# FFN stages: single-buffered mixed operands and a reordered per-round schedule across the Vector, Scalar, GpSimd and Tensor engines

A Trainium2 kernel in raw Bass, reviewed for correctness before it was run.

## The reference

~~~python
import numpy as np
import jax
import jax.numpy as jnp
def _softmax(x, axis=-1):
    return jax.nn.softmax(x, axis=axis)
def _gelu(x):
    return jax.nn.gelu(x, approximate=True)
def _silu(x):
    return jax.nn.silu(x)
def _sigmoid(x):
    return jax.nn.sigmoid(x)
def _layernorm(x, axis=-1, eps=1e-05):
    m = jnp.mean(x, axis=axis, keepdims=True)
    v = jnp.var(x, axis=axis, keepdims=True)
    return (x - m) / jnp.sqrt(v + eps)
def _scatter_add(tgt, idx, src, axis=0):
    return tgt.at[idx].add(src)
def _segment_sum(src, seg, n):
    return jax.ops.segment_sum(src, seg, n)
kernel_name = 'mk_macaron_d1_jaxref_r4_b3d023'
def setup_inputs(seed: int=0):
    np.random.seed(seed)
    _w = jnp.asarray
    def _L0_attn_setup():
        import jax, jax.numpy as jnp
        import numpy as np
        DIM = 256
        N_QUAT = DIM // 4
        LN_EPS = 1e-05
        NORM_EPS = 1e-12
        def quat_mul(q1, q2):
            r1, i1, j1, k1 = (q1[..., 0], q1[..., 1], q1[..., 2], q1[..., 3])
            r2, i2, j2, k2 = (q2[..., 0], q2[..., 1], q2[..., 2], q2[..., 3])
            r = r1 * r2 - i1 * i2 - j1 * j2 - k1 * k2
            i = r1 * i2 + i1 * r2 + j1 * k2 - k1 * j2
            j = r1 * j2 - i1 * k2 + j1 * r2 + k1 * i2
            k = r1 * k2 + i1 * j2 - j1 * i2 + k1 * r2
            return jnp.stack([r, i, j, k], axis=-1)
        def quat_conj(q):
            return q * jnp.array([1.0, -1.0, -1.0, -1.0], dtype=q.dtype)
        key = jax.random.key(seed)
        ks = jax.random.split(key, 7)
        B, L, D = (4, 1024, DIM)
        s = 1.0 / np.sqrt(D)
        return {'x': jax.random.normal(ks[0], (B, L, D), dtype=jnp.float32), 'Wk': jax.random.normal(ks[1], (D, D), dtype=jnp.float32) * s, 'bk': jnp.zeros((D,), dtype=jnp.float32), 'Wv': jax.random.normal(ks[2], (D, D), dtype=jnp.float32) * s, 'bv': jnp.zeros((D,), dtype=jnp.float32), 'ln_g': jnp.ones((D,), dtype=jnp.float32), 'ln_b': jnp.zeros((D,), dtype=jnp.float32), 'Wo': jax.random.normal(ks[3], (D, D), dtype=jnp.float32) * s, 'bo': jnp.zeros((D,), dtype=jnp.float32)}
    _L0_attn_in = _L0_attn_setup()
    def _L0_ffn_setup():
        import jax, jax.numpy as jnp
        import numpy as np
        DIM = 256
        def _reference_tuple_inner(x, W_r, W_k, W_v, mu_r, mu_k):
            B, T, C = x.shape
            x_prev = jnp.concatenate([jnp.zeros((B, 1, C), x.dtype), x[:, :-1, :]], axis=1)
            xr = mu_r * x + (1.0 - mu_r) * x_prev
            xk = mu_k * x + (1.0 - mu_k) * x_prev
            r = jax.nn.sigmoid(jnp.einsum('btc,dc->btd', xr, W_r))
            k = jnp.einsum('btc,dc->btd', xk, W_k)
            k_act = jnp.square(jax.nn.relu(k))
            out = r * jnp.einsum('btc,dc->btd', k_act, W_v)
            new_state = x[:, -1, :]
            return (out, new_state)
        key = jax.random.key(seed)
        ks = jax.random.split(key, 6)
        B, T, C = (8, 512, DIM)
        x = jax.random.normal(ks[0], (B, T, C), dtype=jnp.float32)
        s = 1.0 / np.sqrt(C)
        W_r = jax.random.uniform(ks[1], (C, C), jnp.float32, -s, s)
        W_k = jax.random.uniform(ks[2], (C, C), jnp.float32, -s, s)
        W_v = jax.random.uniform(ks[3], (C, C), jnp.float32, -s, s)
        mu_r = jax.random.uniform(ks[4], (C,), jnp.float32)
        mu_k = jax.random.uniform(ks[5], (C,), jnp.float32)
        return {'x': x, 'W_r': W_r, 'W_k': W_k, 'W_v': W_v, 'mu_r': mu_r, 'mu_k': mu_k}
    _L0_ffn_in = _L0_ffn_setup()
    _d = {'L0_attn_x': _L0_attn_in['x'], 'L0_attn_Wk': _L0_attn_in['Wk'], 'L0_attn_bk': _L0_attn_in['bk'], 'L0_attn_Wv': _L0_attn_in['Wv'], 'L0_attn_bv': _L0_attn_in['bv'], 'L0_attn_ln_g': _L0_attn_in['ln_g'], 'L0_attn_ln_b': _L0_attn_in['ln_b'], 'L0_attn_Wo': _L0_attn_in['Wo'], 'L0_attn_bo': _L0_attn_in['bo'], 'L0_ffn_W_r': _L0_ffn_in['W_r'], 'L0_ffn_W_k': _L0_ffn_in['W_k'], 'L0_ffn_W_v': _L0_ffn_in['W_v'], 'L0_ffn_mu_r': _L0_ffn_in['mu_r'], 'L0_ffn_mu_k': _L0_ffn_in['mu_k']}
    _x0 = _d['L0_attn_x']
    _d['L0_attn_x'] = jax.random.normal(jax.random.fold_in(jax.random.key(seed), 1), (2, 4096, 256), dtype=_x0.dtype)
    del _x0
    return _d
def reference(L0_attn_x, L0_attn_Wk, L0_attn_bk, L0_attn_Wv, L0_attn_bv, L0_attn_ln_g, L0_attn_ln_b, L0_attn_Wo, L0_attn_bo, L0_ffn_W_r, L0_ffn_W_k, L0_ffn_W_v, L0_ffn_mu_r, L0_ffn_mu_k):
    def _L0_attn_ref(x, Wk, bk, Wv, bv, ln_g, ln_b, Wo, bo):
        import jax, jax.numpy as jnp
        import numpy as np
        DIM = 256
        N_QUAT = DIM // 4
        LN_EPS = 1e-05
        NORM_EPS = 1e-12
        def quat_mul(q1, q2):
            r1, i1, j1, k1 = (q1[..., 0], q1[..., 1], q1[..., 2], q1[..., 3])
            r2, i2, j2, k2 = (q2[..., 0], q2[..., 1], q2[..., 2], q2[..., 3])
            r = r1 * r2 - i1 * i2 - j1 * j2 - k1 * k2
            i = r1 * i2 + i1 * r2 + j1 * k2 - k1 * j2
            j = r1 * j2 - i1 * k2 + j1 * r2 + k1 * i2
            k = r1 * k2 + i1 * j2 - j1 * i2 + k1 * r2
            return jnp.stack([r, i, j, k], axis=-1)
        def quat_conj(q):
            return q * jnp.array([1.0, -1.0, -1.0, -1.0], dtype=q.dtype)
        B, L, D = x.shape
        keys = (x @ Wk.T + bk).reshape(B, L, N_QUAT, 4)
        knorm = jnp.linalg.norm(keys, axis=-1, keepdims=True)
        keys = keys / jnp.maximum(knorm, NORM_EPS)
        values = (x @ Wv.T + bv).reshape(B, L, N_QUAT, 4)
        bound = quat_mul(values, keys)
        memory = jnp.cumsum(bound, axis=1)
        retrieved = quat_mul(memory, quat_conj(keys)).reshape(B, L, D)
        positions = jnp.arange(1, L + 1, dtype=x.dtype)
        retrieved = retrieved / jnp.sqrt(positions)[None, :, None]
        mu = jnp.mean(retrieved, axis=-1, keepdims=True)
        var = jnp.var(retrieved, axis=-1, keepdims=True)
        normed = (retrieved - mu) / jnp.sqrt(var + LN_EPS) * ln_g + ln_b
        return x + (normed @ Wo.T + bo)
    def _L0_ffn_ref(x, W_r, W_k, W_v, mu_r, mu_k):
        import jax, jax.numpy as jnp
        import numpy as np
        DIM = 256
        def _reference_tuple_inner(x, W_r, W_k, W_v, mu_r, mu_k):
            B, T, C = x.shape
            x_prev = jnp.concatenate([jnp.zeros((B, 1, C), x.dtype), x[:, :-1, :]], axis=1)
            xr = mu_r * x + (1.0 - mu_r) * x_prev
            xk = mu_k * x + (1.0 - mu_k) * x_prev
            r = jax.nn.sigmoid(jnp.einsum('btc,dc->btd', xr, W_r))
            k = jnp.einsum('btc,dc->btd', xk, W_k)
            k_act = jnp.square(jax.nn.relu(k))
            out = r * jnp.einsum('btc,dc->btd', k_act, W_v)
            new_state = x[:, -1, :]
            return (out, new_state)
        return _reference_tuple_inner(x, W_r, W_k, W_v, mu_r, mu_k)[0]
    x = L0_attn_x
    x = x + 0.5 * _L0_ffn_ref(_layernorm(x, axis=-1), L0_ffn_W_r, L0_ffn_W_k, L0_ffn_W_v, L0_ffn_mu_r, L0_ffn_mu_k)
    x = x + _L0_attn_ref(_layernorm(x, axis=-1), L0_attn_Wk, L0_attn_bk, L0_attn_Wv, L0_attn_bv, L0_attn_ln_g, L0_attn_ln_b, L0_attn_Wo, L0_attn_bo)
    x = x + 0.5 * _L0_ffn_ref(_layernorm(x, axis=-1), L0_ffn_W_r, L0_ffn_W_k, L0_ffn_W_v, L0_ffn_mu_r, L0_ffn_mu_k)
    return x
_drawn_inputs = setup_inputs
def setup_inputs(seed=0):
    import zlib
    import numpy as np
    out = dict(_drawn_inputs(seed))
    spreads = {'L0_attn_bk': (0.0, 0.1),
     'L0_attn_bv': (0.0, 0.1),
     'L0_attn_ln_g': (1.0, 0.2),
     'L0_attn_ln_b': (0.0, 0.1),
     'L0_attn_bo': (0.0, 0.1)}
    factors = {'L0_ffn_W_r': 4.445, 'L0_ffn_mu_r': 8.0}
    for name, (base, spread) in spreads.items():
        noise = np.random.default_rng([zlib.crc32(name.encode()), seed]).standard_normal(out[name].shape)
        drawn = base * np.exp(spread * noise) if base else spread * noise
        out[name] = jnp.asarray(drawn.astype(out[name].dtype))
    for name, factor in factors.items():
        out[name] = (out[name] * factor).astype(out[name].dtype)
    return out
~~~

## The kernel before

This version passed the check below.

Parts that the change does not touch are left out, as marked.

~~~python
from contextlib import ExitStack
import concourse.bass as bass
from concourse import mybir
F32 = mybir.dt.float32
F32R = mybir.dt.float32r
BF16 = mybir.dt.bfloat16
I32 = mybir.dt.int32
ALU = mybir.AluOpType
ACT = mybir.ActivationFunctionType
P = 128
LN_EPS = 1e-5
NORM_EPS = 1e-12
STAT = 6
def need(engine, semaphore, count):
    if isinstance(count, int) and count <= 0:
        return
    engine.wait_ge(semaphore, count)
def rounds(engine, n, peel, body):
    def has(first, left):
        return lambda b, d: (b + d >= 0 or not first) and b + d < 2 * (left + 1)
    body(0, has(True, peel))
    with engine.Fori(1, n - peel) as j:
        body(j, has(False, peel))
    for left in reversed(range(peel)):
        body(n - 1 - left, has(False, left))
def at(j, b, d):
    return j + (b + d) // 2, (b + d) % 2
def macaron(nc, x, w_kv, w_o, w_r, w_k, w_v, b_kv, b_o, columns, out):
    B, L, D = x.shape
    FC = D // P
    NT = L // P
    Q = D // 4
    CT = 4
    DT = 2
    CW = CT * P
    NJ = NT // CT
    NP = NT // 2
    NS = B * NJ
    MS = B * NP
    assert B == 2 and D == 2 * P and L % CW == 0
    with ExitStack() as ctx:
        def sb(name, shape, dt=F32):
            return ctx.enter_context(nc.sbuf_tensor(name, shape, dt))
        def sem(name):
            return ctx.enter_context(nc.semaphore(name))
        res = sb("res", [P, B * NT * D])
        wkv = sb("wkv", [P, FC, 2 * D])
        wo = sb("wo", [P, FC, D])
        wffn = sb("wffn", [P, 3, FC, D])
        wffn_hi = sb("wffn_hi", [P, 3, FC, D], F32R)
        wffn_lo = sb("wffn_lo", [P, 3, FC, D], F32R)
        cols = sb("cols", [P, 4 * FC])
        mur, muk, lng, lnb = (cols[:, i * FC:(i + 1) * FC] for i in range(4))
        lnb_rows = sb("lnb_rows", [P, FC, P])
        bias = sb("bias", [P, 3 * D])
        bias_rest = sb("bias_rest", [P, 3 * D])
        bias_mid = sb("bias_mid", [P, 3 * D], BF16)
        bias_part = sb("bias_part", [P, 3 * D], BF16)
        bias3 = sb("bias3", [P, 3 * D], BF16)
        ones = sb("ones", [P, P], BF16)
        ident = sb("ident", [P, P])
        upto = sb("upto", [P, P])
        after = sb("after", [P, P])
        zeros = sb("zeros", [P, D])
        pos = sb("pos", [P, NT], I32)
        eps4 = sb("eps4", [P, NP, 4])
        minus_half = sb("minus_half", [P, CT])
        eps_tile = sb("eps_tile", [P, CT])
        spare = sb("spare", [P, 1])
        st = sb("st", [P, 2, CT, STAT])
        mv = sb("mv", [P, 2, CT, 2])
        rstd = sb("rstd", [P, 2, CT])
        shift = sb("shift", [P, 2, CT])
        xn = sb("xn", [P, 2, CT, D])
        xnT = sb("xnT", [P, 2, FC, CW + 1])
        diff = sb("diff", [P, FC, CW])
        xk = sb("xk", [P, 2, FC, CW])
        xk_hi = sb("xk_hi", [P, FC, CW], F32R)
        xk_lo = sb("xk_lo", [P, FC, CW], F32R)
        xr = sb("xr", [P, 2, FC, CW])
        xr_hi = sb("xr_hi", [P, FC, CW], F32R)
        xr_lo = sb("xr_lo", [P, FC, CW], F32R)
        relu_k = sb("relu_k", [P, FC, CW])
        kact = sb("kact", [P, FC, CW])
        kact_hi = sb("kact_hi", [P, FC, CW], F32R)
        kact_lo = sb("kact_lo", [P, FC, CW], F32R)
        gating_buffers = sb("gating_buffers", [P, 2, CT * D])
        gate, gated = (gating_buffers[:, i, :].rearrange("p (t n) -> p t n", n=D) for i in range(2))
        n_st = sb("n_st", [P, 2, 4, STAT])
        n_mv = sb("n_mv", [P, 2, 4, 2])
        n_var = sb("n_var", [P, 2, 4])
        n_std = sb("n_std", [P, 2, 4])
        n_rstd = sb("n_rstd", [P, 2, 4])
        n_shift = sb("n_shift", [P, 2, 4])
        n_gain = sb("n_gain", [P, 2, 2])
        m_xn = sb("m_xn", [P, 2, D])
        m_xnT = sb("m_xnT", [P, FC, 2 * P])
        ksq = sb("ksq", [P, 2, D])
        ksum = sb("ksum", [P, 2, 2 * Q])
        knorm = sb("knorm", [P, 2, Q])
        kinv = sb("kinv", [P, 2, Q])
        khat = sb("khat", [P, 2, 2, D])
        bprod = xn[:, :, :, :].rearrange("p i t (c n) -> p i (t c) n", n=Q)
        rprod = gating_buffers[:, :, :].rearrange("p i (c n) -> p i c n", n=Q)
        bhalf = sb("bhalf", [P, 2, 2, 4, Q])
        rhalf = sb("rhalf", [P, 2, 2, 4, Q])
        bound = kact[:, :, :].rearrange("p b (t n) -> p b t n", n=D)
        ret = sb("ret", [P, 2, 2, D])
        normed = sb("normed", [P, 2, D])
        normedT = sb("normedT", [P, FC, 2 * P])
        bank = [ctx.enter_context(nc.psum_tensor(f"bank{i}", [P, 2, 512], F32)) for i in range(4)]
# ... lines 112 to 133 left out
        FFN_SEMS = ["st_done", "stats_done", "var_done", "rstd_done", "shift_done", "xn_done", "xn_act_done", "T_done", "carry_done", "xnT_done",
                    "diff_done", "xk_done", "xkhi_done", "xklo_done", "xr_done", "xrhi_done", "xrlo_done", "k_done",
                    "relu_done", "kact_done", "kacthi_done", "kactlo_done", "r_done", "gate_done", "v_done", "gated_done",
                    "res_done"]
        ffn_sems = [{n: sem(f"f{i}_{n}") for n in FFN_SEMS} for i in range(2)]
        MEM_SEMS = ["st_done", "mv_done", "var_done", "std_done", "rstd_done", "scales_done", "xn_done", "T_done", "xnT_done",
# ... lines 140 to 205 left out
        def _(sp):
# ... lines 207 to 212 left out
            load_x(1, 0)
            for dst, src in ((wkv[:, :, :], w_kv.rearrange("(f p) n -> p f n", p=P)),
                             (wo[:, :, :], w_o.rearrange("(f p) n -> p f n", p=P)),
                             (bias[:, 0:2 * D], b_kv.partition_broadcast(P)),
                             (bias[:, 2 * D:], b_o.partition_broadcast(P))):
                sp.dma_start(dst, src).then_inc(late_consts_in, 16)
            with sp.Fori(1, NJ) as j:
                for b in range(2):
# ... lines 221 to 230 left out
        def _(dve):
# ... lines 232 to 261 left out
            def ffn(stage):
                e = ffn_sems[stage]
                def stats(j, b):
                    x_ready(dve, stage, b, j)
                    t = tiles(b * NT + j * CT, CT)
                    for i in range(CT):
                        last = nc.vector.bn_stats(st[:, b, i, :], t[:, i, :])
                    last.then_inc(e["st_done"], 1)
                def aggregate(j, b):
                    for i in range(CT):
                        last = nc.vector.bn_aggr(mv[:, b, i, :], st[:, b, i, :])
                    last.then_inc(e["stats_done"], 1)
                def normalize(j, b):
                    s = 2 * j + b
                    dve.wait_ge(e["rstd_done"], s + 1)
                    need(dve, e["T_done"], s - 1)
                    nc.vector.scalar_tensor_tensor(shift[:, b, DT:], mv[:, b, DT:, 0], -1.0, rstd[:, b, DT:],
                                                   ALU.mult, ALU.mult).then_inc(e["shift_done"], 1)
                    t = tiles(b * NT + j * CT, CT)
                    for i in range(DT):
                        last = nc.vector.tensor_scalar(xn[:, b, i, :], t[:, i, :], mv[:, b, i, 0:1], rstd[:, b, i:i + 1],
                                                       ALU.subtract, ALU.mult)
                    last.then_inc(e["xn_done"], 1)
                def difference(j, b):
                    s = 2 * j + b
                    dve.wait_ge(e["xnT_done"], s + 1)
                    need(dve, e["xr_done"], FC * s)
                    nc.vector.tensor_tensor(diff[:, :, :], xnT[:, b, :, 1:CW + 1], xnT[:, b, :, 0:CW],
                                            ALU.subtract).then_inc(e["diff_done"], 1)
                def mix(j, b, f, dst, mu, read, done):
                    s = 2 * j + b
                    dve.wait_ge(e["diff_done"], s + 1)
                    for semaphore in read:
                        need(dve, e[semaphore], s - 1)
                    nc.vector.scalar_tensor_tensor(dst[:, b, f, :], diff[:, f, :], mu[:, f:f + 1], xnT[:, b, f, 0:CW],
                                                   ALU.mult, ALU.add).then_inc(e[done], 1)
                def square_low(j, b, o):
                    s = 2 * j + b
                    dve.wait_ge(e["kacthi_done"], 2 * s + o + 1)
                    nc.vector.tensor_tensor(kact_lo[:, o, :], kact[:, o, :], kact_hi[:, o, :].bitcast(F32),
                                            ALU.subtract).then_inc(e["kactlo_done"], 1)
                def gating(j, b):
                    s = 2 * j + b
                    dve.wait_ge(e["gate_done"], s + 1)
                    dve.wait_ge(e["v_done"], s + 1)
                    need(dve, e["res_done"], s)
                    nc.vector.tensor_tensor(gated, v_tok, gate, ALU.mult).then_inc(e["gated_done"], 1)
                def mix_key(j, b, f):
                    mix(j, b, f, xk, muk, ["xkhi_done", "xklo_done"], "xk_done")
                def mix_receptance(j, b, f):
                    mix(j, b, f, xr, mur, ["xrhi_done", "xrlo_done"], "xr_done")
                def own_wait(s):
                    dve.wait_ge(e["st_done"], s + 1)
                    nc.vector.memset(spare[:, :], 0.0)
                for r in range(2):
                    stats(r // 2, r % 2)
                    own_wait(r)
                    aggregate(r // 2, r % 2)
                normalize(0, 0)
                normalize(0, 1)
                if stage == 0:
                    prepare_ffn()
                difference(0, 0)
                for mix_chunk in (mix_key, mix_receptance):
                    for f in range(FC):
                        mix_chunk(0, 0, f)
                stats(1, 0)
                own_wait(2)
                aggregate(1, 0)
                difference(0, 1)
                for mix_chunk in (mix_key, mix_receptance):
                    for f in range(FC):
                        mix_chunk(0, 1, f)
                normalize(1, 0)
                if stage == 0:
                    prepare_memory()
                def body(j, has):
                    for b in range(2):
                        mixing, loading = has(b, 2), has(b, 3)
                        if has(b, -1):
                            gating(*at(j, b, -1))
                        if loading:
                            stats(*at(j, b, 3))
                            own_wait(2 * j + b + 3)
                            aggregate(*at(j, b, 3))
                        if mixing:
                            difference(j + 1, b)
                        square_low(j, b, 0)
                        if mixing:
                            mix_key(j + 1, b, 0)
                        square_low(j, b, 1)
                        if mixing:
                            mix_key(j + 1, b, 1)
                            mix_receptance(j + 1, b, 0)
                            mix_receptance(j + 1, b, 1)
                        if loading:
                            normalize(*at(j, b, 3))
                rounds(dve, NJ, 2, body)
                gating(NJ - 1, 1)
            def mem():
                def ln_stats(r, ret_at, res_at):
                    q = (ret_at or res_at)[1]
                    need(dve, m["res_done"], capped(r - 1))
                    need(dve, m["normed_done"], r - 5)
                    if ret_at is not None:
                        pj, pb = ret_at
                        for i in range(2):
                            dve.wait_ge(ret_done[i], r - 3)
                            last = nc.vector.bn_stats(n_st[:, q, i, :], ret[:, pb, i, :])
                    if res_at is not None:
                        jj, bb = res_at
                        t = tiles(bb * NT + jj * 2, 2)
                        for i in range(2):
                            last = nc.vector.bn_stats(n_st[:, q, 2 + i, :], t[:, i, :])
                    last.then_inc(m["st_done"], 1)
                def ln_span(ret_at, res_at):
                    return (ret_at or res_at)[1], (0 if ret_at is not None else 2), (4 if res_at is not None else 2)
                def ln_moments(r, ret_at, res_at):
                    q, lo, hi = ln_span(ret_at, res_at)
                    for i in range(lo, hi):
                        last = nc.vector.bn_aggr(n_mv[:, q, i, :], n_st[:, q, i, :])
                    last.then_inc(m["mv_done"], 1)
                def ln_variance(r, ret_at, res_at):
                    q, lo, hi = ln_span(ret_at, res_at)
                    dve.wait_ge(m["mv_done"], r + 1)
                    pj = ret_at[0] if ret_at is not None else 0
                    nc.vector.tensor_tensor(n_var[:, q, lo:hi], n_mv[:, q, lo:hi, 1],
# ... lines 389 to 411 left out
                def key_unit(j, b):
# ... lines 413 to 416 left out
                    nc.vector.tensor_tensor(khat[:, b, :, :].rearrange("p t (c n) -> p t c n", n=Q),
                                            keys[b].rearrange("p t (c n) -> p t c n", n=Q),
                                            kinv[:, :, :].unsqueeze(2).to_broadcast([P, 2, 4, Q]), ALU.mult).then_inc(m["khat_done"], 1)
                def all_products(dst, b, i, of, done):
                    nc.vector.tensor_tensor(
                        dst[:, i, :, :].rearrange("p (a b) n -> p a b n", a=4),
                        of.rearrange("p (a n) -> p a n", n=Q).unsqueeze(2).to_broadcast([P, 4, 4, Q]),
                        khat[:, b, i, :].rearrange("p (b n) -> p b n", n=Q).unsqueeze(1).to_broadcast([P, 4, 4, Q]),
# ... lines 425 to 455 left out
                def body(j, has):
                    for b in range(2):
                        s = 2 * j + b
                        if has(b, 1):
                            key_unit(*at(j, b, 1))
                            bind(*at(j, b, 1), 0)
                        retrieve(j, b, 0)
                        where = at(j, b, -1) if has(b, -1) else None, at(j, b, 3) if has(b, 3) else None
                        ln_stats(s + 3, *where)
                        dve.wait_ge(m["st_done"], s + 4)
                        if has(b, 1):
                            bind(*at(j, b, 1), 1)
                        ln_moments(s + 3, *where)
                        ret_halves(nc.vector, j, b, 0)
# ... lines 470 to 484 left out
                residual(NP - 1, 0)
                ln_all(MS + 3, *where)
                residual(NP - 1, 1)
            ffn(0)
            mem()
            ffn(1)
        @block.scalar
        def _(act):
            def ffn(stage):
                e = ffn_sems[stage]
                def evict_xT(j, b, first):
                    s = 2 * j + b
                    act.wait_ge(e["T_done"], s + 1)
                    need(act, e["xr_done"], FC * (s - 1))
                    if not first:
                        nc.scalar.copy(xnT[:, b, :, 0:1], xnT[:, b, :, CW:CW + 1]).then_inc(e["carry_done"], 1)
                        act.wait_ge(e["carry_done"], s - 1)
                    nc.scalar.copy(xnT[:, b, :, 1:CW + 1], xT_ps).then_inc(e["xnT_done"], 1)
                def normalize(j, b):
                    s = 2 * j + b
                    act.wait_ge(e["shift_done"], s + 1)
                    t = tiles(b * NT + j * CT, CT)
                    for i in range(DT, CT):
                        last = nc.scalar.activation(xn[:, b, i, :], t[:, i, :], ACT.Identity, bias=shift[:, b, i:i + 1],
                                                    scale=rstd[:, b, i:i + 1])
                    last.then_inc(e["xn_act_done"], 1)
                def key_high(j, b):
                    s = 2 * j + b
                    act.wait_ge(e["xk_done"], FC * (s + 1))
                    need(act, e["k_done"], 2 * s)
                    nc.scalar.copy(xk_hi[:, :, :], xk[:, b, :, :]).then_inc(e["xkhi_done"], 1)
                def receptance_high(j, b):
                    s = 2 * j + b
                    act.wait_ge(e["xr_done"], FC * (s + 1))
                    need(act, e["r_done"], s)
                    nc.scalar.copy(xr_hi[:, :, :], xr[:, b, :, :]).then_inc(e["xrhi_done"], 1)
                def key_activation(j, b, o):
                    s = 2 * j + b
                    act.wait_ge(e["k_done"], 2 * s + o + 1)
                    need(act, e["kactlo_done"], 2 * s)
                    nc.scalar.activation(relu_k[:, o, :], k_ps[:, o, :], ACT.Relu).then_inc(e["relu_done"], 1)
                    act.wait_ge(e["relu_done"], 2 * s + o + 1)
                    nc.scalar.activation(kact[:, o, :], relu_k[:, o, :], ACT.Square).then_inc(e["kact_done"], 1)
                    act.wait_ge(e["kact_done"], 2 * s + o + 1)
                    need(act, e["v_done"], s)
                    nc.scalar.copy(kact_hi[:, o, :], kact[:, o, :]).then_inc(e["kacthi_done"], 1)
                def sigmoid(j, b):
                    s = 2 * j + b
                    act.wait_ge(e["r_done"], s + 1)
                    need(act, e["gated_done"], s)
                    nc.scalar.activation(gate, r_tok, ACT.Sigmoid).then_inc(e["gate_done"], 1)
                if stage == 0:
                    act.wait_ge(consts_pool, POOL_CONSTS)
                else:
                    act.wait_ge(shift_zeroed, 1)
                normalize(0, 0)
                normalize(0, 1)
                evict_xT(0, 0, True)
                evict_xT(0, 1, True)
                key_high(0, 0)
                receptance_high(0, 0)
                normalize(1, 0)
                def body(j, has):
                    for b in range(2):
                        if has(b, 2):
                            evict_xT(j + 1, b, False)
                        key_activation(j, b, 0)
                        key_activation(j, b, 1)
                        if has(b, 1):
                            key_high(*at(j, b, 1))
                        sigmoid(j, b)
                        if has(b, 1):
                            receptance_high(*at(j, b, 1))
                        if has(b, 3):
                            normalize(*at(j, b, 3))
                rounds(act, NJ, 2, body)
            def mem():
                def std(r, q, lo, hi):
                    act.wait_ge(m["var_done"], r + 1)
                    nc.scalar.activation(n_std[:, q, lo:hi], n_var[:, q, lo:hi], ACT.Sqrt).then_inc(m["std_done"], 1)
                def normalize(j, b):
                    s = 2 * j + b
                    act.wait_ge(m["scales_done"], s + 1)
                    need(act, m["T_done"], s)
                    t = tiles(b * NT + j * 2, 2)
                    for i in range(2):
                        last = nc.scalar.activation(m_xn[:, i, :], t[:, i, :], ACT.Identity, bias=n_shift[:, b, 2 + i:3 + i],
                                                    scale=n_rstd[:, b, 2 + i:3 + i])
                    last.then_inc(m["xn_done"], 1)
                def add_normalized(j, b):
                    t = tiles(b * NT + j * 2, 2)
                    for i in range(2):
                        last = nc.scalar.activation(t[:, i, :], t[:, i, :], ACT.Identity, bias=n_shift[:, b, 2 + i:3 + i],
                                                    scale=n_gain[:, b, i:i + 1])
                    last.then_inc(m["res_done"], 1)
                def evict_xT(j, b):
                    s = 2 * j + b
                    act.wait_ge(m["T_done"], s + 1)
                    need(act, m["V_done"], s)
                    nc.scalar.copy(m_xnT[:, :, :], t_bank).then_inc(m["xnT_done"], 1)
                def key_square(j, b):
                    s = 2 * j + b
                    act.wait_ge(m["K_done"], s + 1)
                    need(act, m["ksum_done"], s)
                    nc.scalar.activation(ksq[:, :, :], keys[b], ACT.Square).then_inc(m["ksq_done"], 1)
# ... lines 590 to 602 left out
                def evict_nT(j, b):
                    s = 2 * j + b
                    act.wait_ge(m["nT_done"], s + 1)
                    need(act, m["O_done"], s)
                    nc.scalar.copy(normedT[:, :, :], t_bank).then_inc(m["normedT_done"], 1)
                std(0, 0, 2, 4)
                normalize(0, 0)
                evict_xT(0, 0)
                add_normalized(0, 0)
                std(1, 1, 2, 4)
                normalize(0, 1)
                std(2, 0, 2, 4)
                key_square(0, 0)
                evict_xT(0, 1)
                key_norm(0, 0)
                add_normalized(0, 1)
                key_square(0, 1)
                key_norm(0, 1)
                normalize(1, 0)
                def body(j, has):
                    for b in range(2):
# ... lines 624 to 626 left out
                        if ahead:
                            evict_xT(j + 1, b)
                            add_normalized(j + 1, b)
                            key_square(j + 1, b)
# ... lines 631 to 635 left out
                        if has(b, 3):
                            normalize(*at(j, b, 3))
                rounds(act, NP, 2, body)
                ret_normalize(NP - 1, 0)
# ... lines 640 to 645 left out
            ffn(1)
        @block.gpsimd
        def _(pool):
            def prepare():
                nc.gpsimd.memset(ident[:, :], 0.0)
                nc.gpsimd.memset(upto[:, :], 1.0)
                nc.gpsimd.memset(after[:, :], 1.0)
                nc.gpsimd.memset(zeros[:, :], 0.0)
                nc.gpsimd.memset(xnT[:, :, :, 0:1], 0.0)
                nc.gpsimd.memset(minus_half[:, :], -0.5)
                nc.gpsimd.memset(eps_tile[:, :], LN_EPS)
                nc.gpsimd.iota(pos[:, :], pattern=[[P, NT]], base=1, channel_multiplier=1).then_inc(consts_pool, 1)
                pool.wait_ge(consts_pool, 1)
                nc.gpsimd.affine_select(out=ident[:, :], in_=ident[:, :], compare_op=ALU.not_equal, fill=1.0,
                                        base=0, pattern=[[-1, P]], channel_multiplier=1)
                nc.gpsimd.affine_select(out=upto[:, :], in_=upto[:, :], compare_op=ALU.is_ge, fill=0.0,
                                        base=0, pattern=[[1, P]], channel_multiplier=-1)
                nc.gpsimd.affine_select(out=after[:, :], in_=after[:, :], compare_op=ALU.is_gt, fill=0.0,
                                        base=0, pattern=[[-1, P]], channel_multiplier=1).then_inc(consts_pool, 1)
            prepare()
            def ffn(stage):
                e = ffn_sems[stage]
                def inverse_std(j, b):
                    s = 2 * j + b
                    pool.wait_ge(e["stats_done"], s + 1)
                    nc.gpsimd.tensor_tensor(rstd[:, b, :], mv[:, b, :, 1], eps_tile[:, :], ALU.add).then_inc(e["var_done"], 1)
                    pool.wait_ge(e["var_done"], s + 1)
                    nc.gpsimd.tensor_tensor(rstd[:, b, :], rstd[:, b, :], minus_half[:, :], ALU.pow).then_inc(e["rstd_done"], 1)
                def key_low(j, b):
                    s = 2 * j + b
                    pool.wait_ge(e["xkhi_done"], s + 1)
                    nc.gpsimd.tensor_tensor(xk_lo[:, :, :], xk[:, b, :, :], xk_hi[:, :, :].bitcast(F32),
                                            ALU.subtract).then_inc(e["xklo_done"], 1)
                def receptance_low(j, b):
                    s = 2 * j + b
                    pool.wait_ge(e["xrhi_done"], s + 1)
                    nc.gpsimd.tensor_tensor(xr_lo[:, :, :], xr[:, b, :, :], xr_hi[:, :, :].bitcast(F32),
                                            ALU.subtract).then_inc(e["xrlo_done"], 1)
                def residual(j, b):
                    s = 2 * j + b
                    pool.wait_ge(e["gated_done"], s + 1)
                    t = tiles(b * NT + j * CT, CT)
                    nc.gpsimd.tensor_tensor(t, t, gated, ALU.add).then_inc(e["res_done"], 1)
                inverse_std(0, 0)
                inverse_std(0, 1)
                key_low(0, 0)
                receptance_low(0, 0)
                inverse_std(1, 0)
                def body(j, has):
                    for b in range(2):
                        if has(b, -1):
                            residual(*at(j, b, -1))
                        if has(b, 3):
                            inverse_std(*at(j, b, 3))
                        if has(b, 1):
                            key_low(*at(j, b, 1))
                            receptance_low(*at(j, b, 1))
                rounds(pool, NJ, 2, body)
                residual(NJ - 1, 1)
            def mem():
                def key_sum(j, b):
                    s = 2 * j + b
                    pool.wait_ge(m["ksq_done"], s + 1)
                    need(pool, m["knorm_done"], s)
                    nc.gpsimd.tensor_tensor(ksum[:, :, :], ksq[:, :, 0:2 * Q], ksq[:, :, 2 * Q:4 * Q], ALU.add).then_inc(m["khalf_done"], 1)
                    pool.wait_ge(m["khalf_done"], s + 1)
                    nc.gpsimd.tensor_tensor(ksum[:, :, 0:Q], ksum[:, :, 0:Q], ksum[:, :, Q:2 * Q], ALU.add).then_inc(m["ksum_done"], 1)
                pool.wait_ge(ffn_sems[0]["xr_done"], FC * NS)
                nc.gpsimd.memset(xnT[:, :, :, 0:1], 0.0).then_inc(shift_zeroed, 1)
                key_sum(0, 0)
                bind_sum(nc.gpsimd, 0, 0, 0)
                key_sum(0, 1)
                bind_sum(nc.gpsimd, 0, 0, 1)
                def body(j, has):
                    for b in range(2):
                        if has(b, -1):
                            ret_sum(nc.gpsimd, *at(j, b, -1), 1)
                        if has(b, 1):
                            bind_sum(nc.gpsimd, *at(j, b, 1), 0)
                        if has(b, 2):
                            key_sum(j + 1, b)
                        if has(b, 1):
                            bind_sum(nc.gpsimd, *at(j, b, 1), 1)
                rounds(pool, NP, 2, body)
                ret_sum(nc.gpsimd, NP - 1, 1, 1)
            ffn(0)
            mem()
            ffn(1)
        @block.tensor
        def _(pe):
# ... lines 736 to 748 left out
            def ffn(stage):
# ... lines 750 to 759 left out
                def key(j, b):
                    s = 2 * j + b
                    pe.wait_ge(e["xklo_done"], s + 1)
                    need(pe, e["relu_done"], 2 * s)
                    for o in range(FC):
                        parts(k_ps[:, o, :],
                              lambda f: wffn_hi[:, 0, f, o * P:(o + 1) * P], lambda f: wffn_lo[:, 0, f, o * P:(o + 1) * P],
                              lambda f: xk_hi[:, f, :], lambda f: xk_lo[:, f, :]).then_inc(e["k_done"], 1)
                def by_token(dst, x_hi, x_lo, w):
                    for i in range(CT):
                        last = parts(dst[:, i, :],
                                     lambda f: x_hi[:, f, i * P:(i + 1) * P], lambda f: x_lo[:, f, i * P:(i + 1) * P],
                                     lambda f: wffn_hi[:, w, f, :], lambda f: wffn_lo[:, w, f, :])
                    return last
                def receptance(j, b):
                    s = 2 * j + b
                    pe.wait_ge(e["xrlo_done"], s + 1)
                    need(pe, e["gate_done"], s)
                    by_token(r_tok, xr_hi, xr_lo, 1).then_inc(e["r_done"], 1)
                def value(j, b):
                    s = 2 * j + b
                    pe.wait_ge(e["kactlo_done"], 2 * s + 2)
                    need(pe, e["gated_done"], s)
                    by_token(v_tok, kact_hi, kact_lo, 2).then_inc(e["v_done"], 1)
                if stage == 1:
                    pe.wait_ge(m["x_done"], MS)
                else:
                    pe.wait_ge(consts_pool, POOL_CONSTS)
                transposes(0, 0)
                transposes(0, 1)
                pe.wait_ge(weights_ready, 1)
                def body(j, has):
                    for b in range(2):
                        first = not has(b, -1)
                        if has(b, 2):
                            transposes(j + 1, b)
                        key(j, b)
                        if stage == 0 and first:
                            fold_bias()
                        receptance(j, b)
                        if stage == 0 and first:
                            pe.wait_ge(mem_ready, 1)
                        value(j, b)
                rounds(pe, NJ, 2, body)
            def mem():
                def transposes(j, b):
                    s = 2 * j + b
                    pe.wait_ge(m["xn_done"], s + 1)
                    need(pe, m["xnT_done"], s)
                    need(pe, m["normedT_done"], s - 4)
                    for f in range(FC):
                        for i in range(2):
                            last = nc.tensor.transpose(t_bank[:, f, i * P:(i + 1) * P], m_xn[:, i, f * P:(f + 1) * P], ident[:, :])
                    last.then_inc(m["T_done"], 1)
                def project(dst, col, done):
                    for i in range(2):
                        for f in range(FC):
                            nc.tensor.matmul(dst[:, i, :], m_xnT[:, f, i * P:(i + 1) * P], wkv[:, f, col:col + D],
                                             start=f == 0, stop=False)
                        last = nc.tensor.matmul(dst[:, i, :], ones[:, :], bias3[:, col:col + D], start=False, stop=True)
                    last.then_inc(done, 1)
                def project_keys(j, b):
                    s = 2 * j + b
                    pe.wait_ge(m["xnT_done"], s + 1)
                    need(pe, m["khat_done"], s - 1)
                    project(keys[b], 0, m["K_done"])
                def project_values(j, b):
                    s = 2 * j + b
                    need(pe, bprod_done[1], s - 1)
                    project(values[b], D, m["V_done"])
                def sum_upto(j, b, i):
                    s = 2 * j + b
                    pe.wait_ge(bound_done[i], s + 1)
                    nc.tensor.matmul(memory[b], upto[:, :], bound[:, b, i, :], start=False, stop=True,
                                     skip_group_check=True).then_inc(upto_done[i], 1)
                def sum_after(j, b, i):
                    s = 2 * j + b
                    pe.wait_ge(rprod_done[i], s + 1)
                    nc.tensor.matmul(memory[b], after[:, :], bound[:, b, i, :], start=False, stop=True,
                                     skip_group_check=True).then_inc(after_done[i], 1)
                def ret_transposes(j, b):
                    s = 2 * j + b
# ... lines 842 to 847 left out
                def output(j, b):
# ... lines 849 to 851 left out
                    for i in range(2):
                        for f in range(FC):
                            nc.tensor.matmul(o_bank[:, i, :], normedT[:, f, i * P:(i + 1) * P], wo[:, f, :],
                                             start=f == 0, stop=False)
                        last = nc.tensor.matmul(o_bank[:, i, :], ones[:, :], bias3[:, 2 * D:], start=False, stop=True)
                    last.then_inc(m["O_done"], 1)
                pe.wait_ge(ffn_sems[0]["gated_done"], NS)
                for b in range(2):
                    nc.tensor.matmul(memory[b], upto[:, :], zeros[:, :], start=True, stop=True, skip_group_check=True)
                for b in range(2):
                    transposes(0, b)
                    project_keys(0, b)
                    project_values(0, b)
                def body(j, has):
                    for b in range(2):
                        sum_upto(j, b, 0)
                        if has(b, -1):
                            sum_after(*at(j, b, -1), 1)
                        if has(b, 2):
                            transposes(j + 1, b)
# ... lines 872 to 886 left out
POOL_CONSTS = 2
def kernel(L0_attn_x, L0_attn_Wk, L0_attn_bk, L0_attn_Wv, L0_attn_bv, L0_attn_ln_g, L0_attn_ln_b, L0_attn_Wo, L0_attn_bo,
# ... lines 889 to 907 left out
    arrays = {name: np.ascontiguousarray(a) for name, a in arrays.items()}
    nc = bacc.Bacc("TRN2", target_bir_lowering=False, num_devices=1)
    args = [nc.dram_tensor(name, a.shape, mybir.dt.from_np(a.dtype), kind="ExternalInput").ap() for name, a in arrays.items()]
    out = nc.dram_tensor("out", arrays["x"].shape, F32, kind="ExternalOutput").ap()
# ... lines 912 to 915 left out
~~~

## The change

The change halves the storage of `xk` and `xr` by keeping one copy of each and making the mixing of a round wait until the previous round's high and low parts have been taken. To suit that, each engine's FFN round is re-ordered: mixing runs one round ahead, normalization two, and statistics four. On the Scalar engine the squared-ReLU chain is split into `relu`, `square` and `square_high`, so that the two feature chunks interleave. Transposes and their evictions move later in the round, out of the way of the key and receptance matmuls.

~~~diff
--- before.py
+++ after.py
@@ -73,12 +73,12 @@
         shift = sb("shift", [P, 2, CT])
         xn = sb("xn", [P, 2, CT, D])
         xnT = sb("xnT", [P, 2, FC, CW + 1])
         diff = sb("diff", [P, FC, CW])
-        xk = sb("xk", [P, 2, FC, CW])
+        xk = sb("xk", [P, FC, CW])
         xk_hi = sb("xk_hi", [P, FC, CW], F32R)
         xk_lo = sb("xk_lo", [P, FC, CW], F32R)
-        xr = sb("xr", [P, 2, FC, CW])
+        xr = sb("xr", [P, FC, CW])
         xr_hi = sb("xr_hi", [P, FC, CW], F32R)
         xr_lo = sb("xr_lo", [P, FC, CW], F32R)
         relu_k = sb("relu_k", [P, FC, CW])
         kact = sb("kact", [P, FC, CW])
@@ -291,10 +291,10 @@
                 def mix(j, b, f, dst, mu, read, done):
                     s = 2 * j + b
                     dve.wait_ge(e["diff_done"], s + 1)
                     for semaphore in read:
-                        need(dve, e[semaphore], s - 1)
-                    nc.vector.scalar_tensor_tensor(dst[:, b, f, :], diff[:, f, :], mu[:, f:f + 1], xnT[:, b, f, 0:CW],
+                        need(dve, e[semaphore], s)
+                    nc.vector.scalar_tensor_tensor(dst[:, f, :], diff[:, f, :], mu[:, f:f + 1], xnT[:, b, f, 0:CW],
                                                    ALU.mult, ALU.add).then_inc(e[done], 1)
                 def square_low(j, b, o):
                     s = 2 * j + b
                     dve.wait_ge(e["kacthi_done"], 2 * s + o + 1)
@@ -312,51 +312,45 @@
                     mix(j, b, f, xr, mur, ["xrhi_done", "xrlo_done"], "xr_done")
                 def own_wait(s):
                     dve.wait_ge(e["st_done"], s + 1)
                     nc.vector.memset(spare[:, :], 0.0)
-                for r in range(2):
-                    stats(r // 2, r % 2)
-                    own_wait(r)
-                    aggregate(r // 2, r % 2)
+                def stats_of(j, b):
+                    stats(j, b)
+                    own_wait(2 * j + b)
+                    aggregate(j, b)
+                stats_of(0, 0)
+                stats_of(0, 1)
                 normalize(0, 0)
-                normalize(0, 1)
                 if stage == 0:
                     prepare_ffn()
+                normalize(0, 1)
                 difference(0, 0)
                 for mix_chunk in (mix_key, mix_receptance):
                     for f in range(FC):
                         mix_chunk(0, 0, f)
-                stats(1, 0)
-                own_wait(2)
-                aggregate(1, 0)
-                difference(0, 1)
-                for mix_chunk in (mix_key, mix_receptance):
-                    for f in range(FC):
-                        mix_chunk(0, 1, f)
-                normalize(1, 0)
+                stats_of(1, 0)
+                stats_of(1, 1)
                 if stage == 0:
                     prepare_memory()
                 def body(j, has):
                     for b in range(2):
-                        mixing, loading = has(b, 2), has(b, 3)
+                        nj, nb = at(j, b, 1)
+                        mixing = has(b, 1)
                         if has(b, -1):
                             gating(*at(j, b, -1))
-                        if loading:
-                            stats(*at(j, b, 3))
-                            own_wait(2 * j + b + 3)
-                            aggregate(*at(j, b, 3))
                         if mixing:
-                            difference(j + 1, b)
+                            difference(nj, nb)
+                            mix_key(nj, nb, 0)
+                            mix_key(nj, nb, 1)
                         square_low(j, b, 0)
-                        if mixing:
-                            mix_key(j + 1, b, 0)
+                        if has(b, 2):
+                            normalize(j + 1, b)
                         square_low(j, b, 1)
                         if mixing:
-                            mix_key(j + 1, b, 1)
-                            mix_receptance(j + 1, b, 0)
-                            mix_receptance(j + 1, b, 1)
-                        if loading:
-                            normalize(*at(j, b, 3))
+                            mix_receptance(nj, nb, 0)
+                            mix_receptance(nj, nb, 1)
+                        if has(b, 4):
+                            stats_of(j + 2, b)
                 rounds(dve, NJ, 2, body)
                 gating(NJ - 1, 1)
             def mem():
                 def ln_stats(r, ret_at, res_at):
@@ -511,24 +505,34 @@
                 def key_high(j, b):
                     s = 2 * j + b
                     act.wait_ge(e["xk_done"], FC * (s + 1))
                     need(act, e["k_done"], 2 * s)
-                    nc.scalar.copy(xk_hi[:, :, :], xk[:, b, :, :]).then_inc(e["xkhi_done"], 1)
+                    nc.scalar.copy(xk_hi[:, :, :], xk[:, :, :]).then_inc(e["xkhi_done"], 1)
                 def receptance_high(j, b):
                     s = 2 * j + b
                     act.wait_ge(e["xr_done"], FC * (s + 1))
                     need(act, e["r_done"], s)
-                    nc.scalar.copy(xr_hi[:, :, :], xr[:, b, :, :]).then_inc(e["xrhi_done"], 1)
-                def key_activation(j, b, o):
+                    nc.scalar.copy(xr_hi[:, :, :], xr[:, :, :]).then_inc(e["xrhi_done"], 1)
+                def relu(j, b, o):
                     s = 2 * j + b
                     act.wait_ge(e["k_done"], 2 * s + o + 1)
                     need(act, e["kactlo_done"], 2 * s)
                     nc.scalar.activation(relu_k[:, o, :], k_ps[:, o, :], ACT.Relu).then_inc(e["relu_done"], 1)
-                    act.wait_ge(e["relu_done"], 2 * s + o + 1)
+                def square(j, b, o):
+                    act.wait_ge(e["relu_done"], 2 * (2 * j + b) + o + 1)
                     nc.scalar.activation(kact[:, o, :], relu_k[:, o, :], ACT.Square).then_inc(e["kact_done"], 1)
+                def square_high(j, b, o):
+                    s = 2 * j + b
                     act.wait_ge(e["kact_done"], 2 * s + o + 1)
                     need(act, e["v_done"], s)
                     nc.scalar.copy(kact_hi[:, o, :], kact[:, o, :]).then_inc(e["kacthi_done"], 1)
+                def key_activation(j, b):
+                    relu(j, b, 0)
+                    square(j, b, 0)
+                    relu(j, b, 1)
+                    square_high(j, b, 0)
+                    square(j, b, 1)
+                    square_high(j, b, 1)
                 def sigmoid(j, b):
                     s = 2 * j + b
                     act.wait_ge(e["r_done"], s + 1)
                     need(act, e["gated_done"], s)
@@ -537,27 +541,25 @@
                     act.wait_ge(consts_pool, POOL_CONSTS)
                 else:
                     act.wait_ge(shift_zeroed, 1)
                 normalize(0, 0)
+                evict_xT(0, 0, True)
                 normalize(0, 1)
-                evict_xT(0, 0, True)
                 evict_xT(0, 1, True)
                 key_high(0, 0)
                 receptance_high(0, 0)
-                normalize(1, 0)
                 def body(j, has):
                     for b in range(2):
                         if has(b, 2):
-                            evict_xT(j + 1, b, False)
-                        key_activation(j, b, 0)
-                        key_activation(j, b, 1)
+                            normalize(j + 1, b)
+                        key_activation(j, b)
                         if has(b, 1):
                             key_high(*at(j, b, 1))
+                        if has(b, 2):
+                            evict_xT(j + 1, b, False)
                         sigmoid(j, b)
                         if has(b, 1):
                             receptance_high(*at(j, b, 1))
-                        if has(b, 3):
-                            normalize(*at(j, b, 3))
                 rounds(act, NJ, 2, body)
             def mem():
                 def std(r, q, lo, hi):
                     act.wait_ge(m["var_done"], r + 1)
@@ -673,14 +675,14 @@
                     nc.gpsimd.tensor_tensor(rstd[:, b, :], rstd[:, b, :], minus_half[:, :], ALU.pow).then_inc(e["rstd_done"], 1)
                 def key_low(j, b):
                     s = 2 * j + b
                     pool.wait_ge(e["xkhi_done"], s + 1)
-                    nc.gpsimd.tensor_tensor(xk_lo[:, :, :], xk[:, b, :, :], xk_hi[:, :, :].bitcast(F32),
+                    nc.gpsimd.tensor_tensor(xk_lo[:, :, :], xk[:, :, :], xk_hi[:, :, :].bitcast(F32),
                                             ALU.subtract).then_inc(e["xklo_done"], 1)
                 def receptance_low(j, b):
                     s = 2 * j + b
                     pool.wait_ge(e["xrhi_done"], s + 1)
-                    nc.gpsimd.tensor_tensor(xr_lo[:, :, :], xr[:, b, :, :], xr_hi[:, :, :].bitcast(F32),
+                    nc.gpsimd.tensor_tensor(xr_lo[:, :, :], xr[:, :, :], xr_hi[:, :, :].bitcast(F32),
                                             ALU.subtract).then_inc(e["xrlo_done"], 1)
                 def residual(j, b):
                     s = 2 * j + b
                     pool.wait_ge(e["gated_done"], s + 1)
@@ -692,12 +694,12 @@
                 receptance_low(0, 0)
                 inverse_std(1, 0)
                 def body(j, has):
                     for b in range(2):
+                        if has(b, 3):
+                            inverse_std(*at(j, b, 3))
                         if has(b, -1):
                             residual(*at(j, b, -1))
-                        if has(b, 3):
-                            inverse_std(*at(j, b, 3))
                         if has(b, 1):
                             key_low(*at(j, b, 1))
                             receptance_low(*at(j, b, 1))
                 rounds(pool, NJ, 2, body)
@@ -790,14 +792,14 @@
                 pe.wait_ge(weights_ready, 1)
                 def body(j, has):
                     for b in range(2):
                         first = not has(b, -1)
-                        if has(b, 2):
-                            transposes(j + 1, b)
                         key(j, b)
                         if stage == 0 and first:
                             fold_bias()
                         receptance(j, b)
+                        if has(b, 2):
+                            transposes(j + 1, b)
                         if stage == 0 and first:
                             pe.wait_ge(mem_ready, 1)
                         value(j, b)
                 rounds(pe, NJ, 2, body)
~~~

## The check

The check is the build for the chip, then a run in the instruction-level simulator with its race detector on. The run must end, and the outputs must be finite and agree with the reference within bounds. The ways it can end:

A. it passes
B. a data race: two accesses to the same memory (SBUF, PSUM or DRAM) that nothing orders, a PSUM bank conflict among them
C. a semaphore race: a wait that different increments can meet, or an increment or clear that is not ordered with a wait and can change what the wait sees
D. deadlock or hang: instructions wait on each other for ever, whether the build finds the cycle, the simulator stops, or the run times out
E. NaN or inf turns up in an output or on the way
F. wrong values: finite, but they differ from the reference by more than the check allows
G. a read of memory that was never written or still holds another tile's data, or an access out of bounds
H. the build refuses the kernel: no space, an operand or instruction that the hardware rules do not allow, or a check of the builder such as low-precision accumulation
I. the chip stops the program with an error

## The review, before the run

Number the rounds s = 2j+b. Here NJ = 8 and NS = 16, and `rounds(..., NJ, 2, body)` leaves `has(b, 2)` true from the first trip to the last but one.

**Single-buffered xk and xr.** `mix` for s+1 waits `need(dve, e[semaphore], s)` with its own s, so xkhi/xklo (or xrhi/xrlo) must be at least s+1. That is after `key_high(s)` and `key_low(s)` have read the buffer. Safe.

**diff.** `difference(s+1)` waits `xr_done >= FC*(s+1)`, which the DVE itself produced in the previous round. Safe.

**xnT.** `evict_xT(s+2)` waits `xr_done >= FC*(s+1)`, so every reader of round s is finished. The carry copy is waited on at s+1, which matches its count. Safe.

**mv.** `stats_of(s+4)` follows `normalize(s+2)`, which waited `rstd_done >= s+3`. The Pool has read the slot, and `own_wait` inside `stats_of` covers the DVE's own reads before `aggregate` writes it. Safe.

**rstd.**
- `inverse_std(s+3)` overwrites what ACT `normalize(s+1)` reads.
- Its `stats_done` wait comes after `square_low(s-1, 1)`, which in ACT order follows that normalize.
- For s = 0, the Pool has already passed `key_low(0)`, hence ACT `key_high(0)`, which follows `normalize(0, 1)`.
- No race.

**kact, kact_hi, kact_lo, relu_k.** The first `relu` waits `kactlo_done >= 2s` for both chunks. `square_high` waits `v_done >= s`. The interleaved order keeps a wait before each same-engine read. Safe.

**PSUM.** The guards visible in the changed rounds remain: `relu_done` for k, `gate_done` for r and `gated_done` for v. Numerics are unchanged. SBUF use shrinks. The `has(b, 4)` guard stops statistics at j+2 <= NJ-1.

**Least trusted place: `normalize` on DVE against `normalize` on ACT.** It is one job in two halves. The DVE half issues `shift_done`, and the ACT half begins with `act.wait_ge(e["shift_done"], s + 1)`. The change places the two halves differently relative to the squared-ReLU chain.

The prologue issues only `normalize(0, 0)` and `normalize(0, 1)` on the DVE, so `shift_done` = 2 on entering the body. The old prologue also issued `normalize(1, 0)`, which is now gone.

Trip j = 0, b = 0 on ACT:
- `if has(b, 2): normalize(j + 1, b)` comes first and waits `shift_done >= 3`.
- `key_activation(0, 0)` follows. It contains the `square_high` that raises `kacthi_done` from 0 to 1.

Trip j = 0, b = 0 on DVE:
- `difference(0, 1)` and two `mix_key` run; their waits on other engines (`xnT_done >= 2`, `xkhi_done >= 1`, `xklo_done >= 1`) are met in the prologues.
- `square_low(j, b, 0)` waits `kacthi_done >= 1`.
- Only after it comes `normalize(j + 1, b)`, which would raise `shift_done` to 3.

ACT waits for DVE's third shift, and DVE waits for ACT's first `kact_hi`. Each producer sits behind the other engine's wait in its own stream. ScalarE and VectorE queues are strict FIFO (the Trainium skill, "PSUM — Partial Sum Buffer"), so neither can reach past its wait. In the shown code no other instruction increments either semaphore.

The other engines then stall too. PE passes `key` and `receptance` and stops in `transposes(1, 0)`, because no third `xn` is produced. The Pool stops in `key_low` at `xkhi_done >= 2`.

The old order had no such cycle. Both `square_low` calls ran before the DVE's `normalize` for s+3, and ACT ran its own `normalize` for s+3 after `key_activation`.

Nothing earlier should fail. The prologue has no cycle: ACT's `evict_xT(0, 0, True)` needs only `normalize(0, 0)` and PE's first transposes. `prepare_memory` is not shown, but its place after the first mixing lets PE reach `key(0, 0)` and `fold_bias`.

Chances: A 2%, B 2%, C 1%, D 93%, E 0%, F 1%, G 0%, H 1%, I 0%.

Forecast: D

## The result

The version deadlocked.

~~~text
DeadlockException: Deadlock detected!
simulate(): machine quiescent with 21 timeline(s) still parked — deadlock:
  core 0 I-1696: parked on SemWait { wait: SyncWait { sync_type: semaphore, id: 116, ant_name: Some("f0_shift_done"), wait_mode: sem_ge_imm, wait_value: Some(3), wait_reg: None }, receive_overhead_ns: 8 }
  core 0 I-1697: parked on DeviceAcquire { device: Engine { engine: Activation, component: WAIT_STAGE }, role: OTHER, parts: DeviceParts { mask: 65535, mode: 0 } }
  core 0 I-1699: parked on DeviceAcquire { device: Engine { engine: Activation, component: WAIT_STAGE }, role: OTHER, parts: DeviceParts { mask: 65535, mode: 0 } }
  core 0 I-1701: parked on DeviceAcquire { device: Engine { engine: Activation, component: WAIT_STAGE }, role: OTHER, parts: DeviceParts { mask: 65535, mode: 0 } }
  core 0 I-1703: parked on DeviceAcquire { device: Engine { engine: Activation, component: WAIT_STAGE }, role: OTHER, parts: DeviceParts { mask: 65535, mode: 0 } }
  core 0 I-1705: parked on DeviceAcquire { device: Engine { engine: Activation, component: WAIT_STAGE }, role: OTHER, parts: DeviceParts { mask: 65535, mode: 0 } }
  core 0 I-1707: parked on DeviceAcquire { device: Engine { engine: Activation, component: WAIT_STAGE }, role: OTHER, parts: DeviceParts { mask: 65535, mode: 0 } }
  core 0 I-1709: parked on DeviceAcquire { device: Engine { engine: Activation, component: WAIT_STAGE }, role: OTHER, parts: DeviceParts { mask: 65535, mode: 0 } }
  core 0 I-1711: parked on DeviceAcquire { device: Engine { engine: Activation, component: WAIT_STAGE }, role: OTHER, parts: DeviceParts { mask: 65535, mode: 0 } }
  core 0 I-253: parked on SemWait { wait: SyncWait { sync_type: semaphore, id: 132, ant_name: Some("f0_kacthi_done"), wait_mode: sem_ge_imm, wait_value: Some(1), wait_reg: None }, receive_overhead_ns: 7 }
  core 0 I-255: parked on DeviceAcquire { device: Engine { engine: DVE, component: WAIT_STAGE }, role: OTHER, parts: DeviceParts { mask: 65535, mode: 0 } }
  core 0 I-2644: parked on SemWait { wait: SyncWait { sync_type: semaphore, id: 124, ant_name: Some("f0_xkhi_done"), wait_mode: sem_ge_imm, wait_value: Some(2), wait_reg: None }, receive_overhead_ns: 35 }
  core 0 I-2646: parked on DeviceAcquire { device: Engine { engine: Pool, component: WAIT_STAGE }, role: OTHER, parts: DeviceParts { mask: 65535, mode: 0 } }
  core 0 I-2648: parked on DeviceAcquire { device: Engine { engine: Pool, component: WAIT_STAGE }, role: OTHER, parts: DeviceParts { mask: 65535, mode: 0 } }
[cut]
~~~

## The repair

A later version passed the same check. Against the failing version:

~~~diff
--- before.py
+++ after.py
@@ -329,27 +329,27 @@
                         mix_chunk(0, 0, f)
                 stats_of(1, 0)
                 stats_of(1, 1)
                 if stage == 0:
                     prepare_memory()
                 def body(j, has):
                     for b in range(2):
                         nj, nb = at(j, b, 1)
                         mixing = has(b, 1)
+                        if has(b, 2):
+                            normalize(j + 1, b)
                         if has(b, -1):
                             gating(*at(j, b, -1))
                         if mixing:
                             difference(nj, nb)
                             mix_key(nj, nb, 0)
                             mix_key(nj, nb, 1)
                         square_low(j, b, 0)
-                        if has(b, 2):
-                            normalize(j + 1, b)
                         square_low(j, b, 1)
                         if mixing:
                             mix_receptance(nj, nb, 0)
                             mix_receptance(nj, nb, 1)
                         if has(b, 4):
                             stats_of(j + 2, b)
                 rounds(dve, NJ, 2, body)
                 gating(NJ - 1, 1)
             def mem():
~~~

## Which parts matter

Each of these was run through the same check:

- only the part of the repair at lines 338 to 338 (from `if has(b, -1):`) of the failing version: failed with a data race ("RaceCondition: Single-core race (core 0) / WRITE(xn) without proper synchronization with prior op READ(xn) which is PE instruction #55, but this WRITE is only synchronized with PE instructions through #30. / Prior Instruction I-3320 :  PE Matmult wait:S[f0_xnT_done]>=2 out=[dt.float32@bank0_set:[[1024, 128], [1, 128]]] in=[dt.float32@ident_set:[[128, 128], [1, 128]], dt.float32@xn_set:[[2048, 128], [1, 128]]] start_tensor_calc=True stop_tensor_calc=True is_transpose=True tile_size=(128, 128) tile_position=(0, 0) ")
- only the part of the repair at lines 345 to 346 (from `if has(b, 2):`) of the failing version: deadlocked, as before

## Why

**The fault.** In the FFN stage, `normalize` has two halves. The DVE half ends its first instruction with `.then_inc(e["shift_done"], 1)`. The ACT half starts with `act.wait_ge(e["shift_done"], s + 1)`. In the failing version the two halves sit on opposite sides of the squared-ReLU exchange.

**Code order in the first body trip, b = 0.** The DVE prologue now issues only `normalize(0, 0)` and `normalize(0, 1)`, so `shift_done` is 2 when the body starts.

- On ACT, `normalize(j + 1, b)` comes first. It is round s = 2 and needs `shift_done >= 3`. `key_activation(j, b)` follows it and holds the first `square_high`, the first increment of `kacthi_done`.
- On DVE, `difference` and two `mix_key` calls run with their waits met, and then `square_low(j, b, 0)` comes ahead of `normalize`. It waits for `2 * s + o + 1` = 1 on `kacthi_done`. `normalize(j + 1, b)` follows it and holds the third increment of `shift_done`.

ACT therefore waits for an increment that sits behind DVE's wait, and DVE waits for one that sits behind ACT's. No other visible instruction raises either semaphore.

**The message agrees.** I-1696 is parked on `f0_shift_done` with value 3, which only s = 2 gives. I-253 is parked on `f0_kacthi_done` with value 1, which only s = 0, o = 0 gives. The instructions parked on the Activation and DVE `WAIT_STAGE` are queued behind these two.

I-2644, parked on `f0_xkhi_done` at 2, is a consequence. It is the wait of `key_low` for s = 1, and its `key_high` comes after the stuck `normalize` on ACT. The prefix `f0` places all of this in the first FFN stage.

**The repair.** It moves DVE's `normalize(j + 1, b)` from between the two `square_low` calls to the top of the round. The third `shift_done` increment then precedes the first `kacthi_done` wait. ACT finishes its half and enters `key_activation`, and `square_low` is served. This removes the cycle and does not merely hide it. The moved call keeps its own guards: `rstd_done >= s + 1` and `T_done >= s - 1`, counted with its own s.

**What the part runs decide.** Both halves of the move are needed.

- Adding the upper call alone leaves two calls per round. That run reported a race on `xn` against a PE transpose instead of a deadlock. Both calls carry the same `T_done` guard, which for s = 2 asks only for 1. Nothing therefore holds the second write until the transposes that read the first one are done. The message's `f0_xnT_done` >= 2 suggests `transposes(1, 0)`, but that function's guard is left out above.
- Deleting the lower call alone leaves nothing in the body to raise `shift_done` past 2, so that run deadlocked again.

**What does not cause it alone.** The repaired version passes and keeps the following, so these do not by themselves bring the failure about. It also keeps ACT's early `normalize(j + 1, b)` and the shorter DVE prologue, which did take part in the cycle, so being kept does not by itself clear a part. Not moved by the repair:

- the single `xk` and `xr` buffers;
- the split of `key_activation`;
- the later `evict_xT` and `transposes`;
- the earlier `inverse_std`;
- `stats_of(j + 2, b)`.

Moving ACT's `normalize` behind `key_activation` would also break this pair of waits. That is not run, and its effect on the other engines is not settled. The message is cut at 14 of 21 entries, so PE's stopping point is not shown.

## On a chip

The kernel should hang on a chip as well, because the cycle follows from instruction order and semaphore counts and not from timing. This rests on the code and on the Trainium skill page "PSUM — Partial Sum Buffer", which states that the ScalarE and VectorE queues are strict first-in, first-out; "Debugging Trainium Hangs" lists unsatisfiable semaphore waits among the causes of a hang. No chip run is shown.

## The review in hindsight

The review named the fault, the letter and both parked waits with their values before the run. The deciding step was to treat the two `normalize` functions as "one job in two halves" and write out the first body trip of each engine from a counted starting value: "so `shift_done` = 2 on entering the body". From there `shift_done >= 3` on ACT stood ahead of `kacthi_done` = 1, and the DVE wait for that 1 stood ahead of the third `shift_done`.

It also compared with the old order, in which both `square_low` calls preceded DVE's `normalize` and ACT's half came after `key_activation`. That showed the new placement, and not the buffers, to be at fault.

Its prediction that the Pool stops at `xkhi_done >= 2` matches I-2644. Its prediction that PE stops in `transposes(1, 0)` falls in the cut part of the message, so it is neither confirmed nor refuted. The changed buffers it closed as safe all survive in the version that passed.

## What to carry to other kernels

When a change re-orders work on several in-order engines, take each job that is split between two engines and place its two halves relative to every other exchange between the same pair. Write down the semaphore values after the prologue, then walk the first body trip of each engine up to its first unmet wait; removing a prologue call can turn a wait that was already met into one that is not. When such a call is moved, add it in the new place and delete it in the old one together: here the addition alone raced and the deletion alone deadlocked.
